# A change to a kernel

A Trainium2 kernel in raw Bass. Each change is traced through the code before it is run; then its result is given, and at the end why.

## The inputs

From the reference program:

~~~python
kernel_name = 'mk_decoder_preln_d1_seqx_r4_4030d6'
~~~

The reference program's inputs, by name, type and shape:

~~~text
x: float32 [8, 512, 256]
ctx_1024: float32 [8, 64, 256]
L0_attn_W_in: float32 [1024, 256]
L0_attn_conv_w: float32 [512, 1, 4]
L0_attn_conv_b: float32 [512]
L0_attn_W_x: float32 [96, 512]
L0_attn_W_dt: float32 [512, 64]
L0_attn_b_dt: float32 [512]
L0_attn_A_log: float32 [512, 16]
L0_attn_D_skip: float32 [512]
L0_attn_W_out: float32 [256, 512]
L0_xattn_Wq: float32 [256, 256]
L0_xattn_bq: float32 [256]
L0_xattn_Wk: float32 [256, 256]
L0_xattn_bk: float32 [256]
L0_xattn_Wv: float32 [256, 256]
L0_xattn_bv: float32 [256]
L0_xattn_Wo: float32 [256, 256]
L0_xattn_bo: float32 [256]
L0_ffn_Wfc_s: float32 [256, 1024]
L0_ffn_bfc_s: float32 [1024]
L0_ffn_Wproj_s: float32 [1024, 256]
L0_ffn_bproj_s: float32 [256]
L0_ffn_Wr: float32 [256, 8]
L0_ffn_Wfc: float32 [8, 256, 1024]
L0_ffn_bfc: float32 [8, 1024]
L0_ffn_Wproj: float32 [8, 1024, 256]
L0_ffn_bproj: float32 [8, 256]
~~~

## The kernel

This version passes the check below. Parts that the changes do not touch are left out, as marked.

~~~python
def build(nc, d):
    import concourse.bass as bass
    from concourse import mybir
    from contextlib import ExitStack
    BF16 = mybir.dt.bfloat16
    F32, F32R, I32 = mybir.dt.float32, mybir.dt.float32r, mybir.dt.int32
    ALU = mybir.AluOpType
    ACT = mybir.ActivationFunctionType
    AX = mybir.AxisListType.X
    P = 128
    B, L, D = d["x"].shape
    N = B * L
    TILES, TB = N // P, L // P
    KD = D // P
    S = d["ctxT"].shape[2] // B
    EI, NS = d["A_log"].shape
    KE = EI // P
    R = d["W_dtT"].shape[0]
    H = 16
    DK = D // H
    HH = H // KD
    NP = H // 2
    PW = 2 * DK
# ... lines 24 to 31 left out
    SCALE = DK ** -0.5
# ... lines 33 to 35 left out
    with ctx:
        class Place:
            def __init__(self, at):
                self.at = at
            def __call__(self, name, shape, dt=F32):
                held = 4
                for n in shape[1:]:
                    held *= n
                t = nc.alloc_sbuf_tensor_at(name, list(shape), dt, offset=self.at)
                self.at += -(-held // 64) * 64
                return t
        sb = Place(-(-nc.sbuf_base // 64) * 64)
        X = sb("X", [P, TILES, D])
        ident = sb("ident", [P, P])
# ... lines 50 to 63 left out
        PS = ctx.enter_context(nc.psum_tensor("PS", [P, 8, 512], F32))
        RG = nc.dram_tensor("routed_rows", [E * ROOM, ROW], F32, kind="Internal").ap()
        def phase_sems(c, names):
            return [c.enter_context(nc.semaphore(n)) for n in names.split()]
# ... lines 68 to 71 left out
        def pool_wait(pool, sem, value):
            pool.wait_ge(sem, value)
            pool.sem_inc(pool_waits, 1)
# ... lines 75 to 82 left out
        def norm_rstd(pool, done, before):
            nc.gpsimd.tensor_tensor(vare[:], mv[:, :, 1], eps4, ALU.add).then_inc(done, 1)
            pool_wait(pool, done, before + 1)
            nc.gpsimd.tensor_tensor(rstd[:], vare[:], half4, ALU.pow).then_inc(done, 1)
        def norm_apply(b, eng=nc.vector, part=range(TB)):
            for t in part:
                last = eng.tensor_scalar(hn[:, t, :], X[:, TB * b + t, :], mv[:, t, 0:1], rstd[:, t:t + 1],
                                         ALU.subtract, ALU.mult)
            return last
        def product(out, w, x, first=True, last=True):
            (wh, wl), (xh, xl) = w, x
            nc.tensor.matmul(out, wh, xh, start=first, stop=False)
            nc.tensor.matmul(out, wh, xl, start=False, stop=False)
            return nc.tensor.matmul(out, wl, xh, start=False, stop=last)
        def low(eng, out, whole, high):
            return eng.tensor_tensor(out, whole, high.bitcast(F32), ALU.subtract)
        SLOT = KE * NS // B
        PWB = 4
        prior = sb.at
# ... lines 102 to 105 left out
        sz = Place(prior)("sz", [P, B, KE * L])
        ab = Place(max(sb.at, prior + 4 * B * KE * L))
        causal = ab("causal", [P, HH * S])
        causal16 = ab("causal16", [P, HH * S], BF16)
        ident16 = ab("ident16", [P, P], BF16)
        yD = ab("yD", [P, KE * L])
        hT_at = ab.at
        hT = ab("hT", [P, 2, KD, L])
        wq, wk, wv, wo = (ab(n, [P, KD, D]) for n in ("wq", "wk", "wv", "wo"))
# ... lines 115 to 124 stand in the diff
            win = tmp("win", [P, KD, EI])
            wout_at = tmp.at
            wout = tmp("wout", [P, KE, D])
            kbd_at = tmp.at
            wx = tmp("wx", [P, KE, R + 2 * NS])
# ... lines 130 to 133 left out
            steps = tmp("steps", [P, L - 1])
            onesrow = tmp("onesrow", [P, L])
# ... lines 136 to 140 left out
            pw = tmp("pw", [P, PWB, L - 1])
            kern = tmp("kern", [P, KE, L])
            kbd = Place(kbd_at)("kbd", [P, B, KD, HG * S])
            gh = [Place(hT_at)("gh0", [P, KE * L], F32R), Place(kbd_at + 4 * B * KD * HH * S)("gh1", [P, KE * L], F32R)]
            gl = Place(prior)("gl", [P, B, KE * L], F32R)
            wouts = (Place(win_at)("wouth", [P, KE, D], F32R), Place(wout_at)("woutl", [P, KE, D], F32R))
            x_in = phase_sems(c, " ".join("x_in_%d" % b for b in range(B)))
            hn_ready = phase_sems(c, "hn_ready_by_dve hn_ready_by_pool")
            z_copied = phase_sems(c, "z_copied_by_act z_copied_by_dve")
            (consts_in, w_in, win_in, kv_in, late_in, small_mm, dve_done, act_done, pw_ready, pw_used, s_chain,
             hn_var, hn_rstd, hT_psum, hT_ready, z_psum, sz_ready, w_split, g_high, g_low, yD_ready, g_ready, o_psum,
             x1_ready, k_psum, kT_ready, v_psum, v_ready, vz, k_ready) = phase_sems(c, """consts_in w_in win_in kv_in
                late_in small_mm dve_done act_done pw_ready pw_used s_chain hn_var hn_rstd hT_psum hT_ready
                z_psum sz_ready w_split g_high g_low yD_ready g_ready o_psum x1_ready k_psum kT_ready v_psum
                v_ready vz k_ready""")
            W_IN, KV_IN, LATE_IN = 16 * 6, 16 * 8, 16 * 7
            with nc.Block() as block:
                @block.sync
                def _(sp):
# ... lines 160 to 168 left out
                    for dst, src in ((ident[:], d["ident"]), (small[:], d["small"])):
# ... lines 170 to 175 left out
                    for k in range(KD):
                        for j in range(2):
                            sp.dma_start(ctx2[:, k, :, j, :],
                                         d["ctxT"][k].rearrange("p (b s) -> p b s", s=S)).then_inc(kv_in, 16)
# ... lines 180 to 186 left out
                    for dst, src in ((tri[:], d["tri"]), (causal[:], d["causal"]), (bq[:], d["bq"]),
                                     (bo[:], d["bo"].to_broadcast([P, D]))):
# ... lines 189 to 191 left out
                def _(pe):
# ... lines 193 to 206 left out
                    def transposes(b):
# ... lines 208 to 211 left out
                        for t in range(TB):
                            for k in range(KD):
                                last = nc.tensor.transpose(PS[:, 4 + k, t * P:(t + 1) * P],
                                                           hn[:, t, k * P:(k + 1) * P], ident[:])
# ... lines 216 to 255 left out
                    def out_part(b):
                        pe.wait_ge(g_low, b + 1)
                        for t in range(TB):
                            if t % 2 == 0:
                                pe.wait_ge(x1_ready, 2 * b + t // 2 + 1)
                            for e in range(KE):
                                at = e * L + t * P
                                last = product(PS[:, 6 + t // 2, (t % 2) * D:(t % 2 + 1) * D],
                                               (gh[b % 2][:, at:at + P], gl[:, b, at:at + P]),
                                               [w[:, e, :] for w in wouts], e == 0, e == KE - 1)
                            if t % 2:
                                last.then_inc(o_psum, 1)
# ... lines 268 to 270 left out
                def _(dve):
                    n = [0]
                    def link(ins):
                        n[0] += 1
                        ins.then_inc(s_chain, 1)
                        dve.wait_ge(s_chain, n[0])
# ... lines 277 to 299 left out
                    link(nc.vector.tensor_scalar(na, t_, -1.0, None, ALU.mult))
# ... lines 301 to 307 left out
                    link(nc.vector.tensor_tensor(ln, ln, ex, ALU.mult))
                    link(nc.vector.tensor_scalar(dl[:, 7, :], u, -1.0, 1e-30, ALU.add, ALU.max))
                    link(nc.vector.reciprocal(dl[:, 7, :], dl[:, 7, :]))
                    link(nc.vector.tensor_tensor(ln, ln, dl[:, 7, :], ALU.mult))
                    link(nc.vector.tensor_scalar(na, u, 1.0, None, ALU.is_equal))
                    link(nc.vector.tensor_tensor(na, na, ex, ALU.mult))
# ... lines 314 to 316 left out
                    link(nc.vector.tensor_scalar(rate[:], rate[:], -2.0 ** -40, None, ALU.mult))
                    for k in range(KE):
                        last = nc.vector.tensor_scalar(rate[:, k, :], rate[:, k, :], dlt_[:, k:k + 1],
                                                       None, ALU.mult)
                    link(last)
                    nc.vector.tensor_scalar(rate[:], rate[:], -1e4 * 2.0 ** -40, 2.0 ** 40, ALU.max,
                                            ALU.mult).then_inc(dve_done, 1)
                    link(nc.vector.tensor_tensor(bc[:, 0:NS], bc[:, 0:NS], bc[:, NS:2 * NS], ALU.mult))
                    for k in range(KE):
                        last = nc.vector.tensor_scalar(coef[:, k, :], bc[:, 0:NS], dlt_[:, k:k + 1],
                                                       None, ALU.mult)
# ... lines 328 to 332 left out
                    for i in range(KE * NS):
# ... lines 334 to 346 left out
                        if i % SLOT == SLOT - 1:
                            dve.wait_ge(z_psum, KE * b + KE)
                            nc.vector.tensor_copy(sz[:, b, (KE - 1) * L:], PS[:, KE - 1, :]).then_inc(z_copied[1], 1)
# ... lines 350 to 352 left out
                        nc.vector.scalar_tensor_tensor(
                            kern[:, k, 1:L], pw[:, i % PWB, :], coef[:, k, m:m + 1], kern[:, k, 1:L],
                            ALU.mult, ALU.add).then_inc(pw_used, 1)
                    for k in range(KE):
                        dve.wait_ge(pw_used, KE * (NS - 1) + k + 1)
                        nc.vector.tensor_tensor_scan(yD[:, k * L:(k + 1) * L], onesrow[:], kern[:, k, :],
                                                     dsk[:, k:k + 1], ALU.mult, ALU.add).then_inc(yD_ready, 1)
                    def residual(b):
                        for i in range(2):
                            dve.wait_ge(o_psum, 2 * b + i + 1)
                            xs = X[:, TB * b + 2 * i:TB * b + 2 * i + 2, :].rearrange("p t d -> p (t d)")
                            nc.vector.tensor_tensor(xs, xs, PS[:, 6 + i, :], ALU.add).then_inc(x1_ready, 1)
                    def gate(b):
                        dve.wait_ge(sz_ready, b + 1)
                        nc.vector.tensor_tensor(sz[:, b, :], sz[:, b, :], yD[:], ALU.mult).then_inc(g_ready, 1)
                    dve.wait_ge(late_in, LATE_IN)
                    nc.vector.tensor_copy(causal16[:], causal[:])
                    nc.vector.tensor_copy(ident16[:], ident[:])
# ... lines 371 to 374 left out
                    for b in range(B):
# ... lines 376 to 379 left out
                        if b:
                            residual(b - 1)
# ... lines 382 to 387 left out
                    residual(B - 1)
                    dve.wait_ge(x1_ready, 2 * B + 2)
                @block.scalar
                def _(act):
# ... lines 392 to 397 left out
                    def evac(b):
# ... lines 399 to 401 left out
                        for k in range(KD):
                            nc.scalar.activation(hT[:, b % 2, k, :], PS[:, 4 + k, :], ACT.Copy).then_inc(hT_ready, 1)
                    COPY_AT = (3, 5, 6)
                    def z_copy(b, e):
                        act.wait_ge(z_psum, KE * b + e + 1)
                        nc.scalar.activation(sz[:, b, e * L:(e + 1) * L], PS[:, e, :],
                                             ACT.Copy).then_inc(z_copied[0], 1)
# ... lines 409 to 427 left out
                    def high(b):
                        act.wait_ge(g_ready, b + 1)
                        if b >= 2:
                            act.wait_ge(o_psum, 2 * (b - 1))
                        nc.scalar.activation(gh[b % 2][:], sz[:, b, :], ACT.Copy).then_inc(g_high, 1)
# ... lines 433 to 436 left out
                    nc.scalar.activation(wouts[0][:], wout[:], ACT.Copy).then_inc(w_split, 1)
                    high(0)
                    act.wait_ge(vz, 1)
                    for b in range(B):
                        act.wait_ge(v_psum, 2 * (b // 2) + 2)
                        for h in range(2):
                            rows = slice(h * S, (h + 1) * S)
                            dst = vbd[rows, b, :].rearrange("p (j c) -> p j c", c=PW)[:, :, h * DK:(h + 1) * DK]
                            src = PS[rows, b // 2, (b % 2) * D:(b % 2 + 1) * D].rearrange("p (j c) -> p j c", c=2 * DK)
                            nc.scalar.activation(dst, src[:, :, h * DK:(h + 1) * DK],
                                                 ACT.Copy).then_inc(v_ready, 1)
                    for b in range(1, B):
                        if b < B - 1:
                            silu(b + 1)
                        high(b)
                @block.gpsimd
                def _(pool):
# ... lines 454 to 462 stand in the diff
                        norm_rstd(pool, hn_rstd, 2 * b)
                        pool_wait(pool, hn_rstd, 2 * b + 2)
                        if b:
                            pool_wait(pool, hT_psum, b)
                        norm_apply(b, nc.gpsimd, range(TB // 2, TB)).then_inc(hn_ready[1], 1)
                    pool_wait(pool, yD_ready, KE)
                    for b in range(B):
                        for m in range(KD):
                            dst = kbd[:, b, m, :].rearrange("p (h s) -> p h s", s=S)
                            last = nc.gpsimd.tensor_tensor(
                                dst, kT[:, m, b, :].unsqueeze(1).to_broadcast([P, HG, S]),
                                groupmask.unsqueeze(2).to_broadcast([P, HG, S]), ALU.mult)
                    last.then_inc(k_ready, 1)
                    pool_wait(pool, k_ready, 1)
                    pool_wait(pool, hn_var, B + 1)
                    norm_rstd(pool, hn_rstd, 2 * B)
        with ExitStack() as c:
            tmp = Place(kbd_at + 4 * B * KD * HG * S)
            gap = Place(sb.at)
            old = Place(win_at)
            NG = P // 32
            wqp = [gap("wq" + n, [P, KD, D], F32R) for n in "hl"]
            wop = [gap("wo" + n, [P, KD, D], F32R) for n in "hl"]
            oTp = [gap("oT" + n, [P, KD, L], F32R) for n in "hl"]
            qT = old("qT", [P, 2, KD, L])
            prT = tmp("prT", [P, KD, NG, L])
            oT = tmp("oT", [P, KD, L])
            mxpad = tmp("mxpad", [P, TB, P])
            mxh = tmp("mxh", [P, L], F32R)
# ... lines 492 to 497 stand in the diff
            hTp = [hTp_at("hTb" + n, [P, KD, L], F32R) for n in "hl"]
            lowrow = small[:, 20:21]
# ... lines 500 to 510 stand in the diff
                return range(2 * i, 2 * i + 2)
            with nc.Block() as block:
                @block.sync
                def _(sp):
# ... lines 515 to 519 left out
                def _(pe):
                    def transpose_x(b, i):
                        u = 2 * b + i
                        pe.wait_ge(hn_ready, TB * b + 2 * i + 2)
                        if u:
                            pe.wait_ge(hT_ready, u)
                        for t in pair(i):
                            for k in range(KD):
# ... lines 528 to 542 stand in the diff
                        if i:
                            pe.wait_ge(n_max, i)
                        for m in range(KD):
                            for half in range(2):
                                rows = slice(half * P // 2, (half + 1) * P // 2)
                                at = PS[:, 4 + half, :].rearrange("p (i m n) -> p i m n", i=2, m=KD)[:, :, m, :]
                                last = nc.tensor.matmul(
                                    at, qT[rows, b % 2, m, t * P:(t + 1) * P],
                                    kbd[rows, b, m, :].rearrange("p (i n) -> p i n", i=2),
                                    start=m == 0, stop=t > 0 and m == KD - 1, skip_group_check=True)
                                if t and m == KD - 1:
                                    last.then_inc(n_psum, 1)
                        if t == 0:
                            for half in range(2):
                                nc.tensor.matmul(PS[:, 4 + half, :], ident16[:], causal16[:], start=False, stop=True,
                                                 skip_group_check=True).then_inc(n_psum, 1)
# ... lines 559 to 565 stand in the diff
                    def key_scores(b, m):
                        pe.wait_ge(mx_ready, b + 1)
# ... lines 568 to 574 stand in the diff
                                             qT[rows, b % 2, m, :], start=True, stop=False, skip_group_check=True)
                        for j in range(NG):
                            rows = slice(32 * j, 32 * j + 32)
                            nc.tensor.matmul(PS[:, j, :], sel[rows, m, :], mxT[rows, :], start=False, stop=False,
                                             skip_group_check=True)
                        for j in range(NG):
                            nc.tensor.matmul(PS[:, j, 0:S], ident16[:], causalT16[:], start=False, stop=True,
                                             skip_group_check=True).then_inc(s_psum, 1)
                    def weigh_values(b):
# ... lines 584 to 601 stand in the diff
                                               [x[:, k, t * P:(t + 1) * P] for x in oTp],
                                               [w[:, k, :] for w in wop], k == 0, k == KD - 1)
                        last.then_inc(y_psum, 1)
# ... lines 605 to 617 stand in the diff
                        ahead, after, behind = b + 1 < B, b + 2 < B, b > 0
                        key_scores(b, 0)
                        if ahead:
                            row_scores(b + 1, 0)
                        if after:
                            transpose_x(b + 2, 0)
                        if behind:
                            project_o(b - 1, 0)
                        if ahead:
                            row_scores(b + 1, 1)
# ... lines 628 to 635 stand in the diff
                            row_scores(b + 1, 3)
# ... lines 637 to 644 stand in the diff
                def _(act):
                    def x_high(b, i):
                        act.wait_ge(hT_psum, 2 * b + i + 1)
                        nc.scalar.activation(hTp[0][:, :, 2 * i * P:2 * (i + 1) * P],
                                             PS[:, XB, :].rearrange("p (k n) -> p k n", k=KD),
                                             ACT.Copy).then_inc(hT_high, 1)
                    def evac_q(b, m):
                        act.wait_ge(q_psum, KD * b + m + 1)
                        nc.scalar.activation(qT[:, b % 2, m, :], PS[:, QB[m], :], ACT.Identity,
                                             bias=bq[:, m:m + 1]).then_inc(qT_ready, 1)
                    def exps(b, m):
                        for j in range(NG):
                            act.wait_ge(s_psum, 2 * NG * b + NG * m + j + 1)
                            nc.scalar.activation(prT[:, m, j, :], PS[:, j, :], ACT.Exp, scale=SCALE).then_inc(p_ready, 1)
# ... lines 659 to 666 stand in the diff
                        x_high(0, i)
                    nc.scalar.activation(wop[0][:], wo[:], ACT.Copy).then_inc(w_high, 1)
                    for m in range(KD):
                        evac_q(0, m)
                    for i in range(2):
# ... lines 672 to 675 left out
                    for b in range(B):
# ... lines 677 to 681 left out
                        if after:
                            x_high(b + 2, 1)
                        if b < 4:
                            if b == 0:
                                act.wait_ge(ws_in, 32)
# ... lines 687 to 697 stand in the diff
                    def rstds(i):
                        pool_wait(pool, hn_var, i + 1)
                        norm_rstd(pool, hn_rstd, 2 * i)
                    def add_bo(b):
                        pool_wait(pool, hn_ready, TB * b + TB)
# ... lines 703 to 706 left out
                    nc.gpsimd.memset(mxpad[:], 0.0).then_inc(mx_zeroed, 1)
                    rstds(1)
                    add_bo(0)
                    for b in range(1, B):
# ... lines 711 to 713 left out
                        if b in (5, 6):
                            if b == 5:
                                pool_wait(pool, ws_high, 4)
                            parts, whole = ((wfs, fcraw), (wps, prraw))[b - 5]
                            low(nc.gpsimd, parts[1][:], whole[:], parts[0][:]).then_inc(ws_low, 1)
                    rstds(B)
                @block.vector
                def _(dve):
                    n = [0]
                    def link(ins):
                        n[0] += 1
                        ins.then_inc(s_chain, 1)
                        dve.wait_ge(s_chain, n[0])
                    def stats_part(b):
                        norm_stats(link, [X[:, TB * b + t, :] for t in range(TB)]).then_inc(hn_var, 1)
                    def apply_part(b, t):
# ... lines 730 to 733 left out
                        nc.vector.tensor_scalar(hn[:, t, :], X[:, j, :], mv[:, t, 0:1], rstd[:, t:t + 1],
                                                ALU.subtract, ALU.mult).then_inc(hn_ready, 1)
                    def x_low(b, i):
                        dve.wait_ge(hT_high, 2 * b + i + 1)
                        cols = slice(2 * i * P, 2 * (i + 1) * P)
                        low(nc.vector, hTp[1][:, :, cols], PS[:, XB, :].rearrange("p (k n) -> p k n", k=KD),
                            hTp[0][:, :, cols]).then_inc(hT_ready, 1)
                    def maxima(b, t):
                        dve.wait_ge(n_psum, 2 * (TB * b + t) + 2)
                        nc.vector.tensor_reduce(mxpad[:, t, :].rearrange("p (j c) -> p j c", j=NG)[:, :, 0:4],
                                                PS[:, 4:6, :].rearrange("p a (h s) -> p (a h) s", s=S),
                                                op=ALU.max, axis=AX).then_inc(n_max, 1)
                    def maxima_twice(b):
                        dve.wait_ge(n_max, TB * b + TB)
                        pad = mxpad[:].rearrange("p t (j c) -> p (t j) c", j=NG)
                        nc.vector.tensor_copy(pad[:, :, 4:8], pad[:, :, 0:4]).then_inc(mx_twice, 1)
                    def maxima_split(b):
# ... lines 751 to 760 stand in the diff
                    def residual(b, i):
                        dve.wait_ge(bo_added, TB * b + 2 * i + 2)
                        dve.wait_ge(y_psum, 2 * b + i + 1)
                        xs = X[:, TB * b + 2 * i:TB * b + 2 * i + 2, :].rearrange("p t d -> p (t d)")
                        nc.vector.tensor_tensor(xs, xs, PS[:, YB, :], ALU.add).then_inc(x2_ready, 1)
# ... lines 766 to 768 left out
                    low(nc.vector, wqp[1][:], wq[:], wqp[0][:]).then_inc(w_split, 1)
# ... lines 770 to 777 left out
                    dve.wait_ge(mx_zeroed, 1)
# ... lines 779 to 789 left out
                    for b in range(B):
                        ahead, after, behind = b + 1 < B, b + 2 < B, b > 0
                        if behind:
# ... lines 793 to 800 left out
                        if behind:
                            residual(b - 1, 0)
                        if b + 3 < B:
                            stats_part(b + 3)
                        if ahead:
# ... lines 806 to 813 stand in the diff
                        if b + 3 < B:
                            for t in range(TB):
                                apply_part(b + 3, t)
                        if b == B - 2:
                            dve.wait_ge(hn_ready, TB * B)
                            dve.wait_ge(x2_ready, 2)
                            norm_stats(link, [X[:, u, :] for u in range(TB)]).then_inc(hn_var, 1)
                        if b == B - 1:
# ... lines 822 to 831 stand in the diff
                        residual(B - 1, i)
                    dve.wait_ge(x2_ready, 2 * B)
        with ExitStack() as c:
            tmp = Place(sb.at)
            wfc = [tmp("wfc" + n, [P, 2, KD, HID], F32R) for n in "hl"]
            wpr = [tmp("wpr" + n, [P, 2, KH, D], F32R) for n in "hl"]
            held_back_at = tmp.at - 4 * KH * D
            bfc = tmp("bfc", [P, E, KH])
            carry = tmp("carry", [P, E])
            (w_in, hn_var, hn_rstd, hn_ready, hT_psum, hT_ready, h_psum, h_ready, y_psum, x3_ready,
             l_psum, l_read, chosen, r_psum, r_read, gates_exp, slots_ready, rows_ready, hn_copied, scattered,
             bias_added, carry_ready, pads_stored, stored, s_chain, pads_zeroed, wr_split, hT_high,
             l_ready, raw_in, e_high, e_low, lT_psum, lT_ready, ends_ready, wr_in) = phase_sems(
# ... lines 845 to 856 left out
            def split_high(par):
                for k in range(KD):
                    nc.scalar.activation(wfc[0][:, par, k], fcraw[:, k], ACT.Copy).then_inc(e_high, 1)
                for k in range(KD):
                    ks = slice(k * KH // KD, (k + 1) * KH // KD)
                    nc.scalar.activation(wpr[0][:, par, ks], prraw[:, ks], ACT.Copy).then_inc(e_high, 1)
            experts_at = tmp.at
            first_rows = Place(experts_at)
            xr = first_rows("xr", [P, 2, ROW])
            x_in, = phase_sems(ctx, "d_x_in")
            rg = RG.rearrange("(n h p) c -> n p h c", h=2, p=P)
            tm = Place(experts_at)
            wr = tm("wr", [P, KD, E])
            lT = tm("lT", [E, L])
            wrp = [tm("wr" + n, [P, KD, E], F32R) for n in "hl"]
            xT_odd = Place(held_back_at)
            xTs = [[tm("xT0" + n, [P, KD, L], F32R) for n in "hl"], [xT_odd("xT1" + n, [P, KD, L], F32R) for n in "hl"]]
            bfs = tm("bfs", [P, KH])
            bps = tm("bps", [P, D])
            act32 = tm("act32", [P, 2, L])
            hid = [tm("hid" + n, [P, KH, L], F32R) for n in "hl"]
# ... lines 878 to 892 left out
            def shared_sync(sp):
                sp.dma_start(wr[:], d["Wr"].rearrange("(k p) e -> p k e", p=P)).then_inc(wr_in, 16)
                for dst, src in ((bfs[:], d["bfc_s"]), (bps[:], d["bproj_s"].to_broadcast([P, D])),
# ... lines 896 to 917 left out
            def shared_tensor(pe, routed_first):
                def transposes(b):
# ... lines 920 to 923 left out
                    for t in range(TB):
                        for k in range(KD):
                            last = nc.tensor.transpose(PS[:, 4 + k, t * P:(t + 1) * P],
                                                       hn[:, t, k * P:(k + 1) * P], ident[:])
                    last.then_inc(hT_psum, 1)
                def up(b, js):
                    for j in js:
                        pe.wait_ge(h_ready, KH * b + j + 1)
                        js = slice(j * P, (j + 1) * P)
                        for k in range(KD):
                            last = product(PS[:, j % 4, :], [w[:, k, js] for w in wfs],
                                           [x[:, k, :] for x in xTs[b % 2]], k == 0, k == KD - 1)
                        last.then_inc(h_psum, 1)
                def logits(b):
                    pe.wait_ge(hT_ready, KD * b + KD)
                    for k in range(KD):
                        last = product(PS[0:E, 4, :], [w[:, k, :] for w in wrp],
                                       [x[:, k, :] for x in xTs[b % 2]], k == 0, k == KD - 1)
                    last.then_inc(lT_psum, 1)
                def transpose_logits(b):
                    pe.wait_ge(lT_ready, b + 1)
                    pe.sem_inc(pe_waits, 1)
                    for t in range(TB):
                        last = nc.tensor.transpose(PS[:, 5, t * E:(t + 1) * E], lT[0:E, t * P:(t + 1) * P],
                                                   ident[0:E, 0:E])
                    last.then_inc(l_psum, 1)
                def ranks(b):
# ... lines 951 to 959 left out
                    last.then_inc(r_psum, 1)
                def down(b, tiles):
                    for t in tiles:
                        if t % 2 == 0:
                            pe.wait_ge(x3_ready, TB * b + t + 2)
                        for j in range(KH):
                            if t == 0:
                                pe.wait_ge(l_ready, KH * b + j + 1 + 2)
                            last = product(PS[:, 6 + t // 2, (t % 2) * D:(t % 2 + 1) * D],
                                           [h[:, j, t * P:(t + 1) * P] for h in hid],
                                           [w[:, j, :] for w in wps], j == 0, j == KH - 1)
                        if t % 2:
                            last.then_inc(y_psum, 1)
                def whole(b, first=2):
# ... lines 974 to 997 left out
                whole(0, 4)
                for b in range(1, B):
                    whole(b)
            def shared_scalar(act):
                def evac(b):
                    act.wait_ge(hT_psum, b + 1)
                    for k in range(KD):
                        nc.scalar.activation(xTs[b % 2][0][:, k, :], PS[:, 4 + k, :], ACT.Copy).then_inc(hT_high, 1)
# ... lines 1006 to 1013 left out
                def copy_rows(b):
                    if b:
                        act.wait_ge(scattered, 16 * 2 * TB * b)
                    nc.scalar.activation(rows[:, :, 0:D], hn[:], ACT.Copy).then_inc(hn_copied, 1)
# ... lines 1018 to 1020 left out
                def evac_logits(b):
                    act.wait_ge(lT_psum, b + 1)
                    nc.scalar.activation(lT[0:E, :], PS[0:E, 4, :], ACT.Copy).then_inc(lT_ready, 1)
                def whole(b, first=2):
# ... lines 1025 to 1044 left out
                whole(0, 4)
                for b in range(1, B):
                    whole(b)
            def shared_gpsimd(pool):
                def rstds(b):
                    pool_wait(pool, hn_var, b + 1)
                    norm_rstd(pool, hn_rstd, 2 * b)
                def add_bias(b):
                    pool_wait(pool, hn_ready, b + 1)
# ... lines 1054 to 1056 left out
                def send_rows(b):
                    pool_wait(pool, slots_ready, b + 1)
                    nc.gpsimd.tensor_copy(rows[:, :, D:ROW], meta[:]).then_inc(rows_ready, 1)
                    nc.gpsimd.tensor_copy(slotc[:], slot[:]).then_inc(rows_ready, 1)
                    pool_wait(pool, rows_ready, 2 * b + 4)
                    pool_wait(pool, hn_copied, b + 1)
# ... lines 1063 to 1067 left out
                pool_wait(pool, w_in, W_IN)
# ... lines 1069 to 1080 left out
                pool_wait(pool, e_low, 2)
                pool_wait(pool, x_in, 16)
                load_weights(pool, 1)
                pool_wait(pool, scattered, 16 * 2 * TB * B)
            def shared_vector(dve, routed_first):
                n = [0]
                def link(ins):
                    n[0] += 1
                    ins.then_inc(s_chain, 1)
                    dve.wait_ge(s_chain, n[0])
# ... lines 1091 to 1100 left out
                def first_of(score, top, choice):
                    link(nc.vector.tensor_reduce(top, score, op=ALU.max, axis=AX))
                    link(nc.vector.tensor_tensor(lg[:, 2, :, :], score,
                                                 top.unsqueeze(2).to_broadcast([P, TB, E]), ALU.is_equal))
                    link(nc.vector.tensor_tensor(lg[:, 2, :, :], lg[:, 2, :, :],
                                                 tiew.unsqueeze(1).to_broadcast([P, TB, E]), ALU.mult))
                    link(nc.vector.tensor_reduce(m4[:, 4, :], lg[:, 2, :, :], op=ALU.max, axis=AX))
                    link(nc.vector.tensor_tensor(choice, lg[:, 2, :, :],
                                                 m4[:, 4, :].unsqueeze(2).to_broadcast([P, TB, E]),
                                                 ALU.is_equal))
                def choose(b):
# ... lines 1112 to 1116 left out
                    link(nc.vector.scalar_tensor_tensor(lg[:, 1, :, :], oh[:, 0, :, :], -BIG, lg[:, 0, :, :],
                                                        ALU.mult, ALU.add))
# ... lines 1119 to 1132 left out
                def place_rows(b):
                    dve.wait_ge(r_psum, b + 1)
                    link(nc.vector.tensor_tensor(pos,
                                                 PS[:, 5, TB * E:2 * TB * E].rearrange("p (t e) -> p t e", e=E),
                                                 carry[:].unsqueeze(1).to_broadcast([P, TB, E]), ALU.add))
                    nc.vector.tensor_tensor(carry[:], carry[:], PS[:, 5, 2 * TB * E:(2 * TB + 1) * E],
                                            ALU.add).then_inc(r_read, 1)
                def place_slots(b, m):
                    if m == 0:
                        dve.wait_ge(rows_ready, 2 * b + 2)
                    link(nc.vector.tensor_tensor(lg[:, 4 + m, :, :], pos, oh[:, m, :, :], ALU.mult))
                    link(nc.vector.tensor_reduce(m4[:, 5 + m, :], lg[:, 4 + m, :, :], op=ALU.add, axis=AX))
                    link(nc.vector.tensor_copy(slot[:, :, m], m4[:, 5 + m, :]))
                def place_gates(b):
                    dve.wait_ge(gates_exp, b + 1)
                    for m, sign in enumerate((0.5, -0.5)):
                        link(nc.vector.tensor_scalar(m4[:, 7, :], m4[:, 3, :], sign, 0.5, ALU.mult, ALU.add))
                        link(nc.vector.tensor_tensor(lg[:, 4 + m, :, :], oh[:, m, :, :],
                                                     m4[:, 7, :].unsqueeze(2).to_broadcast([P, TB, E]),
# ... lines 1152 to 1156 left out
                def residual(b, halves):
                    dve.wait_ge(bias_added, TB * b + TB)
                    for i in halves:
                        dve.wait_ge(y_psum, 2 * b + i + 1)
                        xs = X[:, bass.ds(TB * b + 2 * i, 2), :].rearrange("p t d -> p (t d)")
                        nc.vector.tensor_tensor(xs, xs, PS[:, 6 + i, :], ALU.add).then_inc(x3_ready, 2)
# ... lines 1163 to 1183 left out
                def whole(b, first=2):
# ... lines 1185 to 1232 left out
            def routed_stage():
# ... lines 1234 to 1244 left out
                (x_psum, xT_ready, xr_free, h_psum, h_ready, y_psum, y_read, y_ready, gate_ready,
                 added, y_sent, b_in, xT_high, l_ready, be_ready) = phase_sems(c, """d_x_psum d_xT_ready d_xr_free d_h_psum
# ... lines 1247 to 1290 left out
                def routed_tensor(pe):
                    def one(g, e, par, i):
# ... lines 1293 to 1300 left out
                        for h in range(2):
# ... lines 1302 to 1307 left out
                            last.then_inc(y_psum, 1)
                    every_block(pe, one, lambda pair, e, par: pe.wait_ge(e_low, e * 2 + 2))
                def routed_scalar(act):
                    act.sem_inc(h_ready, HELD)
                    def x_high(g):
                        act.wait_ge(x_psum, g + 1)
                        nc.scalar.activation(xTp[0][:].rearrange("p k n -> p (k n)"), PS[:, 4, :],
                                             ACT.Copy).then_inc(xT_high, 1)
# ... lines 1316 to 1327 left out
                    def head(pair, e, par):
                        nc.scalar.activation(be[:, par, :], bfc[:, bass.ds(e, 1), :].rearrange("p a j -> p (a j)"),
                                             ACT.Copy).then_inc(be_ready, 1)
# ... lines 1331 to 1334 left out
                    nc.scalar.dma_start(bpr[:].rearrange("p e d -> p (e d)"),
                                        d["bproj"].to_broadcast([P, E * D])).then_inc(b_in, 16)
                    every_block(act, gelus, head)
                def routed_gpsimd(pool):
                    pool.sem_inc(y_sent, 1)
                    pool_wait(pool, stored, 16 * B + 16)
                    def send(g, e, par, i):
                        pool_wait(pool, y_ready, g * 2 + 2)
# ... lines 1343 to 1346 left out
                        pool_wait(pool, added, g * 32 + 32)
                        pool.sem_inc(y_sent, 1)
                        with pool.If(i * E + e < E - 2):
                            pool_wait(pool, e_low, e * 2 + 4)
# ... lines 1351 to 1353 left out
                def routed_vector(dve):
                    dve.sem_inc(y_read, 2)
                    def one(g, e, par, i):
# ... lines 1357 to 1371 left out
                        for h in range(2):
                            dve.wait_ge(y_psum, g * 2 + h + 1)
# ... lines 1374 to 1376 left out
                        for h in range(2):
                            dve.wait_ge(y_read, g * 2 + 3 + h)
                            nc.vector.tensor_scalar(y[:, h, :], y[:, h, :], gate[:, h:h + 1], None,
                                                    ALU.mult).then_inc(y_ready, 1)
# ... lines 1381 to 1409 left out
def kernel(x, ctx_1024, L0_attn_W_in, L0_attn_conv_w, L0_attn_conv_b, L0_attn_W_x, L0_attn_W_dt, L0_attn_b_dt,
# ... lines 1411 to 1418 left out
    P = 128
    Bb, L, D = nd(x).shape
    S = nd(ctx_1024).shape[1]
# ... lines 1422 to 1470 left out
~~~

## The check

Each version is built for the chip and then run in the instruction-level simulator with its race detector on. The run must end, and the outputs must be finite and agree with the reference within bounds. A version can fail by a data race, a semaphore race, a deadlock, NaN or inf, wrong values, a read of memory that it has not written, or a refusal by the build. The simulator fills memory that was never written with NaN and refuses most reads of bytes that still belong to an earlier tile. The race detector takes semaphore waits and drains, with what follows from them, as order. Queue order serves between TensorE's matmuls and transposes, except in the row-tile case below; on another engine it does not order a compute instruction's write after an earlier compute instruction's read, whatever the distance. It also counts as data races, when nothing orders them, two engines on one PSUM bank and 32-partition quadrant, reads included; two matmuls from different row tiles of one tiling mode into one bank and quadrant; and two Pool instructions in which different Q7 cores both read or both write the same 16 partitions, the cores being counted from each operand's start partition. A wait on an engine's compute instruction covers its earlier compute instructions. Most reads of SBUF or PSUM bytes last written under another tensor's name are refused, padding included.

## Change 1, to the kernel above

~~~diff
--- before.py
+++ after.py
@@ -115,10 +115,11 @@
         bq, bk = ab("bq", [P, KD]), ab("bk", [P, KD])
         bv = ab("bv", [1, D])
         bo = ab("bo", [P, D])
+        ctx2_at = ab.at
         ctx2 = ab("ctx2", [P, KD, B, 2, S])
         kT = ab("kT", [P, KD, B, S])
         vbd = ab("vbd", [P, B, NP * PW])
-        onesbd = ab("onesbd", [P, PW])
+        onesbd = ab("onesbd", [P, KD, PW])
         with ExitStack() as c:
             tmp = Place(ab.at)
             win_at = tmp.at
@@ -454,9 +455,10 @@
                     nc.gpsimd.memset(vbd[:], 0.0).then_inc(vz, 1)
                     nc.gpsimd.memset(onesbd[:], 0.0).then_inc(vz, 1)
                     pool_wait(pool, vz, 2)
-                    for h in range(2):
-                        nc.gpsimd.memset(onesbd[h * S:(h + 1) * S, h * DK:(h + 1) * DK], 1.0).then_inc(vz, 1)
-                        pool_wait(pool, vz, 3 + h)
+                    for m in range(KD):
+                        for h in range(2):
+                            nc.gpsimd.memset(onesbd[h * S:(h + 1) * S, m, 2 * m + h:2 * m + h + 1], 1.0).then_inc(vz, 1)
+                            pool_wait(pool, vz, 3 + 2 * m + h)
                     pool_wait(pool, consts_in, 32)
                     for b in range(B):
                         pool_wait(pool, hn_var, b + 1)
@@ -492,6 +494,10 @@
             mxT = tmp("mxT", [P, L], F32R)
             selraw = tmp("selraw", [P, KD, P])
             sel = tmp("sel", [P, KD, P], F32R)
+            used = Place(ctx2_at)
+            denT = used("denT", [P, L])
+            rec = used("rec", [P, TB, NG, 4])
+            recs = used("recs", [P, KD, TB, P])
             causalT = tmp("causalT", [P, S])
             causalT16 = tmp("causalT16", [P, S], BF16)
             hTp_at = Place(hT_at)
@@ -500,11 +506,12 @@
             (hn_var, hn_rstd, hn_ready, hT_psum, hT_ready, q_psum, qT_ready, bo_added, n_psum, n_max, mx_twice,
              mxT_psum, mx_high, mx_ready, s_psum, p_ready, o_psum, o_divided, oT_high, oT_ready, y_psum, x2_ready,
              s_chain, ws_in, ws_high, ws_low, hT_high, w_high, w_split, t_in, consts_ready,
-             mx_zeroed) = phase_sems(
+             mx_zeroed, den_psum, den_ready, dT_psum, rec_ready, r_psum, o_copied, recs_ready) = phase_sems(
                 c, """b_hn_var b_hn_rstd b_hn_ready b_hT_psum b_hT_ready b_q_psum b_qT_ready b_bo_added b_n_psum
                 b_n_max b_mx_twice b_mxT_psum b_mx_high b_mx_ready b_s_psum b_p_ready b_o_psum b_o_divided
                 b_oT_high b_oT_ready b_y_psum b_x2_ready b_chain b_ws_in b_ws_high b_ws_low b_hT_high b_w_high
-                b_w_split b_t_in b_consts_ready b_mx_zeroed""")
+                b_w_split b_t_in b_consts_ready b_mx_zeroed b_den_psum
+                b_den_ready b_dT_psum b_rec_ready b_r_psum b_o_copied b_recs_ready""")
             XB, YB, MB = 6, 7, 7
             QB = (6, 4)
             def pair(i):
@@ -528,15 +535,14 @@
                                 last = nc.tensor.transpose(PS[:, XB, (k * 2 + t % 2) * P:(k * 2 + t % 2 + 1) * P],
                                                            hn[:, t, k * P:(k + 1) * P], ident[:])
                         last.then_inc(hT_psum, 1)
-                    def project_q(b):
+                    def project_q(b, m):
                         pe.wait_ge(hT_ready, 2 * b + 2)
                         if b:
                             pe.wait_ge(n_max, TB * b)
-                        for m in range(KD):
-                            for k in range(KD):
-                                last = product(PS[:, QB[m], :], [w[:, k, m * P:(m + 1) * P] for w in wqp],
-                                               [x[:, k, :] for x in hTp], k == 0, k == KD - 1)
-                            last.then_inc(q_psum, 1)
+                        for k in range(KD):
+                            last = product(PS[:, QB[m], :], [w[:, k, m * P:(m + 1) * P] for w in wqp],
+                                           [x[:, k, :] for x in hTp], k == 0, k == KD - 1)
+                        last.then_inc(q_psum, 1)
                     def row_scores(b, t):
                         i = TB * b + t
                         pe.wait_ge(qT_ready, KD * b + KD)
@@ -559,7 +565,7 @@
                     def transpose_maxima(b):
                         pe.wait_ge(mx_twice, b + 1)
                         if b > 1:
-                            pe.wait_ge(x2_ready, 2 * (b - 1))
+                            pe.wait_ge(x2_ready, 2 * (b - 1) - 1)
                         for t in range(TB):
                             last = nc.tensor.transpose(PS[:, MB, t * P:(t + 1) * P], mxpad[:, t, :], ident[:])
                         last.then_inc(mxT_psum, 1)
@@ -568,7 +574,7 @@
                         if m:
                             pe.wait_ge(p_ready, 2 * NG * b + NG)
                         elif b:
-                            pe.wait_ge(o_divided, KD * b)
+                            pe.wait_ge(o_divided, b)
                         for j in range(NG):
                             rows = slice(32 * j, 32 * j + 32)
                             nc.tensor.matmul(PS[:, j, :], kbd[rows, b, m, j % 2 * P:(j % 2 + 1) * P],
@@ -584,18 +590,33 @@
                         pe.wait_ge(p_ready, 2 * NG * b + 2 * NG)
                         for m in range(KD):
                             for j in range(NG):
+                                last = nc.tensor.matmul(PS[32 * j:32 * j + 32, 2, :], onesbd[:, m, :], prT[:, m, j, :],
+                                                        start=m == 0, stop=m == KD - 1, skip_group_check=True)
+                        last.then_inc(den_psum, 1)
+                        for m in range(KD):
+                            for j in range(NG):
                                 at = (m * NG + j) * PW
-                                nc.tensor.matmul(PS[32 * j:32 * j + 32, m, :], vbd[:, b, at:at + PW],
-                                                 prT[:, m, j, :], start=True, stop=True, skip_group_check=True)
-                            for j in range(NG):
-                                last = nc.tensor.matmul(PS[32 * j:32 * j + 32, 2 + m, :], onesbd[:],
+                                last = nc.tensor.matmul(PS[32 * j:32 * j + 32, m, :], vbd[:, b, at:at + PW],
                                                         prT[:, m, j, :], start=True, stop=True, skip_group_check=True)
-                            last.then_inc(o_psum, 1)
+                        last.then_inc(o_psum, 1)
+                    def transpose_sums(b):
+                        pe.wait_ge(den_ready, b + 1)
+                        for t in range(TB):
+                            last = nc.tensor.transpose(PS[:, 3, t * P:(t + 1) * P], denT[:, t * P:(t + 1) * P], ident[:])
+                        last.then_inc(dT_psum, 1)
+                    def spread_inverse(b):
+                        for m in range(KD):
+                            pe.wait_ge(recs_ready, KD * b + m + 1)
+                            for t in range(TB):
+                                last = nc.tensor.transpose(PS[:, 2 + m, t * P:(t + 1) * P], recs[:, m, t, :], ident[:])
+                        last.then_inc(r_psum, 1)
                     def project_o(b, i):
                         u = 2 * b + i
                         pe.wait_ge(oT_ready, KD * b + KD)
                         if u:
                             pe.wait_ge(x2_ready, u)
+                        if i:
+                            pe.wait_ge(mx_ready, min(b + 3, B))
                         for t in pair(i):
                             for k in range(KD):
                                 last = product(PS[:, YB, t % 2 * D:(t % 2 + 1) * D],
@@ -605,13 +626,15 @@
                     for i in range(2):
                         transpose_x(0, i)
                     pe.wait_ge(w_split, 1)
-                    project_q(0)
+                    for m in range(KD):
+                        project_q(0, m)
                     for t in range(TB):
                         row_scores(0, t)
                         if t % 2:
                             transpose_x(1, t // 2)
                     transpose_maxima(0)
-                    project_q(1)
+                    for m in range(KD):
+                        project_q(1, m)
                     pe.wait_ge(w_split, 2)
                     pe.wait_ge(consts_ready, 1)
                     for b in range(B):
@@ -628,8 +651,6 @@
                         key_scores(b, 1)
                         if ahead:
                             row_scores(b + 1, 2)
-                        if behind:
-                            project_o(b - 1, 1)
                         if after:
                             transpose_x(b + 2, 1)
                         if ahead:
@@ -637,8 +658,13 @@
                         weigh_values(b)
                         if ahead:
                             transpose_maxima(b + 1)
+                        transpose_sums(b)
                         if after:
-                            project_q(b + 2)
+                            for m in range(KD):
+                                project_q(b + 2, m)
+                        spread_inverse(b)
+                        if behind:
+                            project_o(b - 1, 1)
                     for i in range(2):
                         project_o(B - 1, i)
                 @block.scalar
@@ -659,8 +685,24 @@
                     def maxima_high(b):
                         act.wait_ge(mxT_psum, b + 1)
                         nc.scalar.activation(mxh[:], PS[:, MB, :], ACT.Copy).then_inc(mx_high, 1)
+                    def evac_sums(b):
+                        act.wait_ge(den_psum, b + 1)
+                        nc.scalar.activation(denT[:], PS[:, 2, :], ACT.Copy).then_inc(den_ready, 1)
+                    def evac_o(b):
+                        act.wait_ge(o_psum, b + 1)
+                        if b:
+                            act.wait_ge(oT_ready, KD * b)
+                        nc.scalar.activation(oT[:].rearrange("p m n -> p (m n)"),
+                                             PS[:, 0:2, :].rearrange("p a n -> p (a n)"), ACT.Copy).then_inc(o_copied, 1)
+                    def spread(b, m):
+                        act.wait_ge(rec_ready, b + 1)
+                        nc.scalar.activation(recs[:, m].rearrange("p t (j c d) -> p (t j) c d", j=NG, c=2),
+                                             rec[:].rearrange("p t j c -> p (t j) c")[:, :, 2 * m:2 * m + 2].unsqueeze(3)
+                                             .to_broadcast([P, TB * NG, 2, DK]), ACT.Copy).then_inc(recs_ready, 1)
                     def o_high(b, m):
-                        act.wait_ge(o_divided, KD * b + m + 1)
+                        act.wait_ge(o_divided, b + 1)
+                        if b:
+                            act.wait_ge(y_psum, 2 * b)
                         nc.scalar.activation(oTp[0][:, m, :], oT[:, m, :], ACT.Copy).then_inc(oT_high, 1)
                     nc.scalar.activation(wqp[0][:], wq[:], ACT.Copy).then_inc(w_high, 1)
                     for i in range(2):
@@ -687,11 +729,15 @@
                             to, whole = ((wfs, fcraw), (wps, prraw))[b // 2]
                             part = slice(b % 2 * (whole.shape[1] // 2), (b % 2 + 1) * (whole.shape[1] // 2))
                             nc.scalar.activation(to[0][:, part], whole[:, part], ACT.Copy).then_inc(ws_high, 1)
+                        evac_sums(b)
                         if ahead:
                             maxima_high(b + 1)
+                        evac_o(b)
                         for m in range(KD):
+                            spread(b, m)
                             if after:
                                 evac_q(b + 2, m)
+                        for m in range(KD):
                             o_high(b, m)
                 @block.gpsimd
                 def _(pool):
@@ -751,10 +797,16 @@
                         dve.wait_ge(mx_high, b + 1)
                         nc.vector.scalar_tensor_tensor(mxT[:], mxh[:].bitcast(F32), lowrow, PS[:, MB, :],
                                                        ALU.mult, ALU.add).then_inc(mx_ready, 1)
-                    def divide(b, m):
-                        dve.wait_ge(o_psum, KD * b + m + 1)
-                        link(nc.vector.reciprocal(oT[:, m, :], PS[:, 2 + m, :]))
-                        nc.vector.tensor_tensor(oT[:, m, :], PS[:, m, :], oT[:, m, :], ALU.mult).then_inc(o_divided, 1)
+                    def invert_sums(b):
+                        dve.wait_ge(dT_psum, b + 1)
+                        nc.vector.reciprocal(rec[:].rearrange("p t j c -> p (t j) c"),
+                                             PS[:, 3, :].rearrange("p (j c) -> p j c", c=32)[:, :, 0:4]).then_inc(rec_ready, 1)
+                    def divide(b):
+                        dve.wait_ge(o_copied, b + 1)
+                        dve.wait_ge(r_psum, b + 1)
+                        whole = oT[:].rearrange("p m n -> p (m n)")
+                        nc.vector.tensor_tensor(whole, whole, PS[:, 2:4, :].rearrange("p a n -> p (a n)"),
+                                                ALU.mult).then_inc(o_divided, 1)
                     def o_low(b, m):
                         dve.wait_ge(oT_high, KD * b + m + 1)
                         low(nc.vector, oTp[1][:, m, :], oT[:, m, :], oTp[0][:, m, :]).then_inc(oT_ready, 1)
@@ -806,8 +858,6 @@
                             maxima(b + 1, 2)
                         if after:
                             x_low(b + 2, 1)
-                        if behind:
-                            residual(b - 1, 1)
                         if ahead:
                             maxima(b + 1, 3)
                             maxima_twice(b + 1)
@@ -822,10 +872,12 @@
                             dve.wait_ge(hn_rstd, 2 * B + 2)
                             dve.wait_ge(hT_psum, 2 * B)
                             norm_apply(0)
-                        divide(b, 0)
                         if ahead:
                             maxima_split(b + 1)
-                        divide(b, 1)
+                        invert_sums(b)
+                        divide(b)
+                        if behind:
+                            residual(b - 1, 1)
                     for m in range(KD):
                         o_low(B - 1, m)
                     for i in range(2):
~~~

### Trace

**Step 1, the hunks in order.**
- `ctx2_at = ab.at` names the address of `ctx2`. `onesbd` grows from [P, PW] to [P, KD, PW].
- The Pool memsets of `onesbd` now run over m and h, with waits on `vz` 3 to 6.
- `denT`, `rec` and `recs` are placed over `ctx2`, and seven semaphores are added.
- `project_q` takes m.
- `transpose_maxima` waits `x2_ready` one lower. `key_scores` waits `o_divided` at b.
- `weigh_values` puts sums in bank 2 and values in banks 0 and 1. `transpose_sums` (bank 3) and `spread_inverse` (banks 2, 3) are new. `project_o(.,1)` gains a wait on `mx_ready` and moves to the end of the trip.
- ACT gains `evac_sums`, `evac_o` and `spread`. `o_high` gains a `y_psum` wait.
- DVE gets `invert_sums` and a single `divide`. `residual(b-1, 1)` moves to the end of the trip.

**Step 2, sizes.** `PS` transposes use banks 4+k and `YB` holds two rows of D, so D=256, KD=2, DK=16, PW=32, TB=4, L=512, NG=4, S=64. The test `b in (5, 6)` and eight x tiles per core suggest B=8.

**Step 3, placement.** `denT` is 2048 B, `rec` 4·4·4·4=256 B and `recs` 4·2·4·128=4096 B, 6400 B together. `ctx2` is 1024·B, or 8192 B at B=8 (7168 B at B=7), so the three stay inside it. `ctx2` feeds K and V in the first phase and no printed second-phase line reads it. `kT` and `vbd` lie behind it. `onesbd` shifts what follows by 128 B; the total cannot be formed from printed lines. Where `wfs` and `wps` lie is left out.

**Step 4, first-phase memsets.** `vbd` gives vz 1 and `onesbd` gives 2, then wait 2. Next (m,h)=(0,0) gives 3 and waits 3; (0,1) 4, 4; (1,0) 5 and 3+2+0=5; (1,1) 6, 6. The h=1 memset starts at partition 64, so Q7 core 0 writes there where core 4 wrote before. The Trainium skill's GPSIMD page says consecutive Pool instructions are no barrier, and each `pool_wait` supplies one. Columns 2m+h are 0 to 3.

**Step 5, do the sums land where the inverse reads them?** `PS[32j+c, 2, l]` gets Σ onesbd[p,m,c]·prT[p,m,j,l]. At c=2m+h this is the sum for head (m,j,h); the other m contributes 0. Per quadrant j, m=0 starts and m=1 adds. By the PSUM page `start` clears only bank × written quadrants, so j=1 does not disturb j=0, and nothing else starts in bank 2 between. All 32 columns of each quadrant are written, so `denT` is finite throughout. Every K is 128 rows, so no second row tile arises.

**Step 6, the inverse.** The transpose gives PS[l, 3, tP+32j+c]. The view `(j c)`, c=32 yields [P,16,32], and [:,:,0:4] picks exactly the four nonzero sums, so the zero columns never reach `reciprocal`. `spread` reads [P,16,2,1→16] and writes `recs[:, m]` as (t j) c d with t step 128, j step 32: mergeable, 3 free dims. The second transpose puts 1/sum at partition 32j+16h+d of bank 2+m, the layout of `vbd` output. `divide` takes one SBUF and one PSUM input, legal on VectorE. The two-bank reads are permitted on trn2.

**Step 7, banks 0 to 3.** Can `key_scores(b,0)` overwrite live data? It waits `o_divided` ≥ b, which is `divide(b-1)`; that waited `o_copied` b (banks 0, 1 read) and `r_psum` b. In `spread_inverse` m=0 writes bank 2, read by `evac_sums`; PE waited `den_ready`. m=1 writes bank 3, read by `invert_sums`; `recs_ready` follows `rec_ready`. `transpose_sums` writes bank 3 after `weigh_values` waited all `p_ready`. All are ordered by waits.

**Step 8, bank 7.** In trip b the order on PE is `project_o(b-1,0)`, `transpose_maxima(b+1)`, `project_o(b-1,1)`. The middle one waits x2_ready ≥ 2b-1. `residual(b-1,0)` has u=2b-2 and raises it to 2b-1: exact. `project_o(b-1,1)` waits mx_ready ≥ b+2, which is `maxima_split(b+1)`, itself after `mx_high`. Numbers: b=1 needs x2 1 and mx 3; b=4 needs 7 and 6; b=7 skips the maxima and min gives 8. `project_o(b,0)` then waits x2 ≥ 2b, which is `residual(b-1,1)`. The tail waits 14 and 15 at B=8, both reached.

**Step 9, SBUF reuse.** `oT`: `evac_o(b)` waits oT_ready 2b, so `o_low(b-1)` has read it, and `o_high(b-1)` before that. `oTp`: `o_high(b)` waits y_psum 2b, reached by `project_o(b-1,1)` with u=2b-1; without it the moved projection would race, and this line closes it. `oTp[1]` follows through `oT_high`. `rec`: `invert_sums(b+1)` waits `dT_psum`, issued by PE after it waited `recs_ready` of b. `recs` and `denT`: their next writers wait on increments of later PE instructions, and matmuls complete in order. `mxh` and `mxT` hold by `mx_ready` at `key_scores` and `mxT_psum`.

**Step 10, deadlock, middle trip b.** PE after `weigh_values`: maxima wait `mx_twice` b+2 and x2 2b-1, both earlier on DVE. `transpose_sums` needs `evac_sums`, which precedes `maxima_high` on ACT. `project_q(b+2)` needs hT_ready 2b+6 and n_max 4b+8, earlier on DVE. `spread_inverse` m=1 needs `spread(b,1)`, behind `evac_q(b+2,0)`, which needs `project_q(b+2,0)`, earlier on PE. `divide` needs `r_psum` and `o_copied`, neither depending on it. `o_high(b)` needs y_psum 2b from PE, whose waits are `oT_ready` 2b, x2 2b-1 and mx b+2, all met before `divide`. `residual(b-1,1)` follows. `o_low(b-1)` in trip b is in an omitted block, but `project_o(b-1,0)` already needed it there. First trip: no y or x2 wait. Last trip: `after` and `ahead` drop out, `spread` still runs, and `residual(B-2,1)` precedes `o_low(B-1)`.

**Step 11, neighbours of the moved residual.** At b=B-2 DVE waits x2 ≥ 2, long past. At b=B-1 it waits `hn_rstd` and `hT_psum` 2B, neither resting on the moved residual in a printed line. The names and count: 39 phase semaphores against the first phase's 42 at B=8, so the limit on semaphores is no nearer.

**Step 12, banks 4 and 6.** `project_q` keeps both waits for each m. `transpose_x(b+2,0)` comes after `row_scores(b+1,0)` waited `qT_ready`, so ACT has read bank 6. Splitting the loop leaves the PE order unchanged.

**Step 13, weighing.** No fault came out. The riskiest new access is `o_high(b)` writing `oTp` beside the delayed `project_o(b-1,1)`, closed by `act.wait_ge(y_psum, 2 * b)`; next is bank 7, closed by `pe.wait_ge(mx_ready, min(b + 3, B))`. What remains is unseen placement and unseen lines. The forecast is a pass.

Verdict before the run: it passes the check (chance of passing: 86 in 100).

### Result

The version passed the check.

## Why change 1 passed

A near version deadlocked:

~~~text
DeadlockException: Deadlock detected!
simulate(): machine quiescent with 24 timeline(s) still parked — deadlock:
  core 0 I-2062: parked on SemWait { wait: SyncWait { sync_type: semaphore, id: 167, ant_name: Some("b_x2_ready"), wait_mode: sem_ge_imm, wait_value: Some(2), wait_reg: None }, receive_overhead_ns: 29 }
  core 0 I-3025: parked on SemWait { wait: SyncWait { sync_type: semaphore, id: 157, ant_name: Some("b_mxT_psum"), wait_mode: sem_ge_imm, wait_value: Some(3), wait_reg: None }, receive_overhead_ns: 8 }
[cut]
~~~

From that version to this one:

~~~diff
--- before.py
+++ after.py
@@ -566,5 +566,5 @@
                         pe.wait_ge(mx_twice, b + 1)
                         if b > 1:
-                            pe.wait_ge(x2_ready, 2 * (b - 1))
+                            pe.wait_ge(x2_ready, 2 * (b - 1) - 1)
                         for t in range(TB):
                             last = nc.tensor.transpose(PS[:, MB, t * P:(t + 1) * P], mxpad[:, t, :], ident[:])
@@ -616,4 +616,6 @@
                         if u:
                             pe.wait_ge(x2_ready, u)
+                        if i:
+                            pe.wait_ge(mx_ready, min(b + 3, B))
                         for t in pair(i):
                             for k in range(KD):
~~~

The easiest place to break is PSUM bank 7, shared by `YB` and `MB`. The change moves `project_o(b - 1, 1)` behind `transpose_maxima(b + 1)` on the tensor queue, so `residual(b - 1, 1)` cannot have run when the maxima are transposed. In trip b only `residual(b - 1, 0)` has, and `x2_ready` stands at 2b-1. The line `pe.wait_ge(x2_ready, 2 * (b - 1) - 1)`, called with b+1, asks for exactly that.

The near version asked for 2b. In trip 1 that is 2 against a count of 1, and the increment lies behind the waiting queue. The message fits: one wait is on `b_x2_ready` for 2, another on `b_mxT_psum` for 3, the value `maxima_high(2)` needs. That these are this pair is likely; the message names no source line. The rule comes from the code: a wait must not need work queued behind it.

The other differing line, `pe.wait_ge(mx_ready, min(b + 3, B))`, states that bank 7 has been read before the projection overwrites it. By the printed order `spread_inverse(b)` already implies this: `recs_ready` follows `rec_ready`, and `invert_sums(b)` follows `maxima_split(b + 1)`. A version without that line alone is not run.

`oTp` is kept by `act.wait_ge(y_psum, 2 * b)`.

On a chip. No chip run of this version is shown, and a pass in the simulator leaves that open.

The trace in hindsight. Step 8 decided it, with `x2_ready` 2b-1 called exact; step 10 completed the cycle check. Recounted, trip 1 needs 1 and 3, trip 4 needs 7 and 6, and the tail 14 and 15 at B=8: all hold. The 39 and 42 semaphores, the 6400 B and `hT_ready` 2b+6 hold too.

Step 2's "eight x tiles per core" has no printed source; B=8 follows from the printed shape of x, [8, 512, 256]. Steps 3, 10 and 11 rested partly on left-out lines: the total space, the place of `wfs` and `wps`, and `o_low(b-1)`. The pass settles those doubts for the simulator.

To carry over. When a projection and its residual are moved behind another user of the same PSUM bank, recount every wait on the residual's semaphore against what is queued before it, and check that the bank's other readers are finished before the moved write.
